# A change to a kernel

A Trainium2 kernel in raw Bass. Each change is traced through the code before it is run; then its result is given, and at the end why.

## The inputs

From the reference program:

~~~python
kernel_name = 'mk_adj_ffn_d2_adj_r2_713ed9'
~~~

The reference program's inputs, by name, type and shape:

~~~text
x: float32 [2048, 128]
adj: int32 [2048, 2048]
L0_gnn_W_gcn: float32 [127, 127]
L0_gnn_W_att: float32 [128, 128]
L0_gnn_a_att: float32 [256, 1]
L0_ffn_weight: float32 [128, 128]
L0_ffn_bias: float32 [128]
L1_gnn_W: float32 [128, 128]
L1_gnn_a: float32 [256, 1]
L1_ffn_Wq_pk: float32 [128, 1024]
L1_ffn_pk_keys: float32 [2, 128, 8, 64]
L1_ffn_Wq: float32 [128, 1024]
L1_ffn_keys_table: float32 [131072, 128]
L1_ffn_values_table: float32 [131072, 128]
L1_ffn_Wo: float32 [1024, 128]
~~~

## The kernel

This version passes the check below. Parts that the changes do not touch are left out, as marked.

~~~python
from contextlib import ExitStack
import concourse.bass as bass
from concourse import mybir
F32 = mybir.dt.float32
BF16 = mybir.dt.bfloat16
I32 = mybir.dt.int32
U32 = mybir.dt.uint32
ALU = mybir.AluOpType
ACT = mybir.ActivationFunctionType
X = mybir.AxisListType.X
P = 128
N = 2048
T = N // P
D = 128
G = 4
GT = T // G
GC = N // G
HEADS = 8
NKEY = 128
TOPK = 16
DK = D // 2
NKV = NKEY * NKEY
# ... lines 23 to 31 left out
LNS_EPS = 1e-8
ALPHA = 0.2
RING = 4
# ... lines 35 to 40 stand in the diff
GROUPS = [(0, 2), (2, 6), (6, 10), (10, 14), (14, 16)]
GROUP_AT = {21: 0, 47: 1, 62: 2}
QUERY_AT = {22: 0, 33: 1, 48: 2, 57: 3}
# ... lines 44 to 52 left out
STAIRS = [(0, 1, 16), (1, 1, 8), (2, 2, 5), (4, 4, 3), (8, 8, 1)]
NCAND = sum(n * w for _, n, w in STAIRS)
# ... lines 55 to 57 left out
    def one(self):
        self.n += 1
        return 1
def build(nc, x_d, adj_d, wg_d, watt_d, aatt_d, wffn_d, bffn_d, wgat_d, agat_d, wpkq_d, pkk_d, table_d, wo_d, out_d):
    with ExitStack() as ctx:
        def sb(name, shape, dt=F32):
            return ctx.enter_context(nc.sbuf_tensor(name, shape, dt))
        def sem(name):
            return ctx.enter_context(nc.semaphore(name))
        ps = ctx.enter_context(nc.psum_tensor("ps", [P, 8, 512], F32))
# ... lines 68 to 70 left out
        ring = sb("ring", [P, RING, TOPK, 2 * D])
# ... lines 72 to 84 left out
        maskb = ring[:, :, :, :].rearrange("p r k c -> p (r k c)").bitcast(BF16).rearrange("p (t n) -> p t n", t=T)
        ptg = work[:, 0:N].rearrange("p (s n) -> p s n", s=4)
        normed = ptg[:, 3, :].rearrange("p (t d) -> p t d", t=4)
        stagedf = staged[:, :, :].bitcast(F32)
        def prow_of(layer, t):
            s = t % ROW_SLOTS[layer]
            return prow[:, s, :] if s < 3 else stagedf[:, s - 3, :]
        kv = work[:, 0:2 * N].rearrange("p (t c) -> p t c", t=T)
        kT = work[:, 2 * N:3 * N]
        prob = work[:, 3 * N:5 * N].rearrange("p (s n) -> p s n", s=2)
        ident = sb("ident", [P, P])
        causal = sb("causal", [P, P])
        iota = sb("iota", [P, NCAND])
# ... lines 98 to 120 left out
        keyd = sb("keyd", [P, 2 * NKEY])
# ... lines 122 to 124 left out
        sim = sb("sim", [P, 2, 2 * NKEY])
        simr = sb("simr", [P, 2, NKEY])
        pos = sb("pos", [P, 2, TOPK], U32)
        half = sb("half", [P, 2, 2, TOPK])
        cand = sb("cand", [P, 2, NCAND])
        candr = sb("candr", [P, NCAND])
        best = sb("best", [P, 2, TOPK])
        bpos = sb("bpos", [P, TOPK], U32)
# ... lines 133 to 150 stand in the diff
        prec = sb("prec", [P, 4])
        oT = sb("oT", [P, P])
        in_w, in_wg, in_fold, in_adj = sem("in_w"), sem("in_wg"), sem("in_fold"), [sem(f"in_adj{i}") for i in range(3)]
        in_x = [sem(f"in_x{i}") for i in range(G)]
        fold_full, fold_sb, norm_ok = sem("fold_full"), sem("fold_sb"), sem("norm_ok")
        u_full, u_copied, squares_ok, elu_ok = sem("u_full"), sem("u_copied"), sem("squares_ok"), sem("elu_ok")
        s_raw, s2c_ok, factor_ok, bias_ok = sem("s_raw"), sem("s2c_ok"), sem("factor_ok"), sem("bias_ok")
        abs_full, sig_ok = sem("abs_full"), sem("sig_ok")
        const_pool = sem("const_pool")
        wg_zero, const_ok, sign_ok = sem("wg_zero"), sem("const_ok"), sem("sign_ok")
        staged_free, dve_done = sem("staged_free"), sem("dve_done")
        to_act, from_act = sem("to_act"), sem("from_act")
        rows_ready, tr_full, tr_sb = sem("rows_ready"), sem("tr_full"), sem("tr_sb")
        prep_sb = sem("prep_sb")
        abs_ready, sgn_full, sgn_sb = sem("abs_ready"), sem("sgn_full"), sem("sgn_sb")
        t_ready, wide_full, s2w_ok = sem("t_ready"), sem("wide_full"), sem("s2w_ok")
        p_ready, p_used, pt_full, pt_sb = sem("p_ready"), sem("p_used"), sem("pt_full"), sem("pt_sb")
        hp_full, hp_free, sums_ok = sem("hp_full"), sem("hp_free"), sem("sums_ok")
        h_full, h_sb, s2_full, s2_sb = sem("h_full"), sem("h_sb"), sem("s2_full"), sem("s2_sb")
        bank7_free, act_ln = sem("bank7_free"), sem("act_ln")
        head_in, head_used, wo_in, wo_used = sem("head_in"), sem("head_used"), sem("wo_in"), sem("wo_used")
        qp_full, qp_sb, sim_full, sim_sb, sim_free = sem("qp_full"), sem("qp_sb"), sem("sim_full"), sem("sim_sb"), sem("sim_free")
# ... lines 173 to 178 stand in the diff
        out_ready, out_done = sem("out_ready"), sem("out_done")
        block = ctx.enter_context(nc.Block())
        @block.sync
        def _(sp):
# ... lines 183 to 191 left out
            def load_head(h):
                sp.dma_start(wpkq[:, :], wpkq_d[h]).then_inc(head_in, 16)
                sp.dma_start(keyd[0:DK, 0:NKEY], pkk_d[h, 0:DK, :]).then_inc(head_in, 16)
                sp.dma_start(keyd[DK:2 * DK, NKEY:2 * NKEY], pkk_d[h, DK:2 * DK, :]).then_inc(head_in, 16)
# ... lines 196 to 198 left out
            with sp.Fori(1, HEADS) as h:
# ... lines 200 to 212 left out
        def _(pool):
            nc.gpsimd.memset(wg, 0.0).then_inc(wg_zero, 1)
            nc.gpsimd.memset(keyd[:, :], 0.0).then_inc(const_pool, 1)
            nc.gpsimd.memset(ident[:, :], 0.0).then_inc(const_pool, 1)
# ... lines 217 to 219 left out
            nc.gpsimd.affine_select(out=ident[:, :], in_=ident[:, :], compare_op=ALU.not_equal, fill=1.0,
# ... lines 221 to 223 left out
            nc.gpsimd.iota(iota[:, :], pattern=[[1, NCAND]], base=0, channel_multiplier=0,
# ... lines 225 to 227 left out
            for g in range(G):
                pool.wait_ge(norm_ok, G + g + 1)
                part = xs[:, g * GT:(g + 1) * GT, :]
                nc.gpsimd.tensor_tensor(part, part, bffn[:, :].unsqueeze(1).to_broadcast([P, GT, D]), ALU.add).then_inc(bias_ok, 1)
            def gather(t):
                pool.wait_ge(rows_full, 1)
                pool.sem_inc(rows_full, -1)
                pool.wait_ge(slot_free, 1)
                pool.sem_inc(slot_free, -1)
# ... lines 237 to 243 stand in the diff
                    gather(t)
        @block.vector
        def _(dve):
# ... lines 247 to 249 left out
            def bc(a, w):
                return a.unsqueeze(2).to_broadcast([P, T, w])
# ... lines 252 to 257 left out
            def variance(lo, hi):
# ... lines 259 to 262 left out
                v.tensor_scalar(S[0][:, lo:hi], mv[:, lo:hi, 1], LN_EPS, None, ALU.add).then_inc(to_act, 1)
            def inverse(lo, hi):
# ... lines 265 to 270 left out
                v.tensor_scalar(tmp, tmp, -0.5, 1.5, ALU.mult, ALU.add).then_inc(dve_done, c.one())
# ... lines 272 to 297 left out
            v.scalar_tensor_tensor(S[4], S[5], 1.0, S[6], ALU.add, ALU.mult).then_inc(dve_done, c.one())
# ... lines 299 to 301 left out
            v.tensor_scalar(wabs[:, :], wabs[:, :], LNS_EPS, None, ALU.add).then_inc(prep_sb, 1)
            dve.wait_ge(squares_ok, G)
            v.tensor_scalar(S[3], S[3], NORM2_MIN, None, ALU.max).then_inc(to_act, 1)
            def tangent_squares(g):
# ... lines 306 to 308 left out
                for i in range(GT):
                    t = g * GT + i
                    v.tensor_tensor_reduce(hB[:, t, 1:D], s2t[:, t, 1:D], s2t[:, t, 1:D], 1.0, 0.0,
                                           ALU.mult, ALU.add, S[10][:, t:t + 1]).then_inc(dve_done, c.one())
            tangent_squares(0)
            ask()
            v.tensor_tensor(S[9], S[5], S[8], ALU.add).then_inc(to_act, 1)
# ... lines 316 to 347 left out
            v.scalar_tensor_tensor(S[7], S[11], ARC_ROOT, S[6], ALU.max, ALU.add).then_inc(to_act, 1)
# ... lines 349 to 364 left out
            def masked(layer, t):
                col = slice(t, t + 1)
                if layer == 0:
# ... lines 368 to 371 left out
                    if t >= ROW_SLOTS[0]:
                        dve.wait_ge(p_used, 1)
                        dve.sem_inc(p_used, -1)
                    v.tensor_tensor_reduce(prow_of(0, t), s2b[:, :], maskb[:, t, :], 1.0, LOWEST,
                                           ALU.add, ALU.max, mrow[:, t:t + 1]).then_inc(dve_done, c.one())
                    dve.wait_ge(dve_done, c.n)
                    v.tensor_tensor(mq[:, col], mrow[:, col], s1[:, col], ALU.add).then_inc(dve_done, c.one())
# ... lines 379 to 387 left out
                row = prow_of(1, t)
                v.tensor_tensor_reduce(row, row, maskb[:, t, :], 1.0, LOWEST,
                                       ALU.add, ALU.max, mrow[:, col]).then_inc(dve_done, c.one())
                dve.wait_ge(dve_done, c.n)
                v.tensor_scalar(nb[:, col], mrow[:, col], -1.0, None, ALU.mult).then_inc(t_ready, 1)
                if t % RING == RING - 1:
                    dve.sem_inc(slot_free, 1)
            def lifted(t):
                if t >= ROW_SLOTS[1]:
                    dve.wait_ge(p_used, 1)
                    dve.sem_inc(p_used, -1)
                v.scalar_tensor_tensor(prow_of(1, t), s2w[:, :], lift[:, t:t + 1], s2b[:, :],
                                       ALU.add, ALU.max).then_inc(dve_done, c.one())
# ... lines 401 to 408 left out
            def rows_done(layer):
                dve.wait_ge(p_used, ROW_SLOTS[layer])
                dve.sem_inc(p_used, -ROW_SLOTS[layer])
# ... lines 412 to 414 left out
            def early_elu_out(g):
                cols = slice(g * GC, (g + 1) * GC)
                ask()
                v.scalar_tensor_tensor(uf[:, cols], hT[:, cols], -1.0, uf[:, cols], ALU.add, ALU.max).then_inc(elu_ok, 1)
# ... lines 419 to 435 left out
            def elu_in(g):
                lo, hi = GROUPS[g]
                part = u[:, lo:hi, :]
# ... lines 439 to 441 left out
                v.tensor_tensor(part, part, rinv[:, lo:hi].unsqueeze(2).to_broadcast([P, hi - lo, D]), ALU.mult).then_inc(dve_done, c.one())
                dve.wait_ge(dve_done, c.n)
                v.tensor_scalar(fin[:, 0:hi - lo, :], part, 0.0, None, ALU.min).then_inc(to_act, 1)
            def elu_out(g):
                lo, hi = GROUPS[g]
                part = fin[:, 0:hi - lo, :]
                ask()
                v.scalar_tensor_tensor(part, part, -1.0, u[:, lo:hi, :], ALU.add, ALU.max).then_inc(dve_done, c.one())
                dve.wait_ge(dve_done, c.n)
                v.tensor_tensor(xs[:, lo:hi, :], xs[:, lo:hi, :], part, ALU.add).then_inc(dve_done, c.one())
# ... lines 452 to 458 left out
                v.tensor_scalar(S[0][:, lo:hi], mv[:, lo:hi, 1], LN_EPS, None, ALU.add).then_inc(to_act, 1)
            def normal(g):
# ... lines 461 to 467 left out
                v.tensor_scalar(tmp, tmp, -0.5, 1.5, ALU.mult, ALU.add).then_inc(dve_done, c.one())
# ... lines 469 to 474 left out
            v.tensor_scalar(S[4], S[3], 1.0, None, ALU.add).then_inc(dve_done, c.one())
# ... lines 476 to 480 left out
            v.scalar_tensor_tensor(S[13], S[7], ARC_ROOT, S[6], ALU.max, ALU.add).then_inc(to_act, 1)
# ... lines 482 to 486 left out
            for g in range(G):
                four = slice(g * GT, (g + 1) * GT)
                v.tensor_tensor(xn[:, four, :], u[:, four, :],
                                S[15][:, four].unsqueeze(2).to_broadcast([P, GT, D]), ALU.mult).then_inc(to_act, 1)
            for g in range(G):
                four = slice(g * GT, (g + 1) * GT)
                ask()
                v.tensor_scalar(hB[:, four, :], xn[:, four, :], 0.5, 0.5, ALU.mult, ALU.add).then_inc(sig_ok, 1)
                if g >= 2:
                    dve.wait_ge(sig_ok, g + 1)
                    for t in range(g * GT, (g + 1) * GT):
                        v.tensor_tensor_reduce(u[:, t, 1:D], hB[:, t, 1:D], hB[:, t, 1:D], 1.0, 0.0,
                                               ALU.mult, ALU.add, S[3][:, t:t + 1]).then_inc(dve_done, c.one())
# ... lines 500 to 511 left out
            for t in range(T):
                v.scalar_tensor_tensor(xs[:, t, 1:D], hB[:, t, 1:D], S[10][:, t:t + 1], xs[:, t, 1:D],
                                       ALU.mult, ALU.add).then_inc(dve_done, c.one())
            ask()
            v.tensor_tensor(xs[:, :, 0], xs[:, :, 0], S[1], ALU.add).then_inc(dve_done, c.one())
# ... lines 517 to 525 left out
            for g in range(G):
                cols = slice(g * GC, (g + 1) * GC)
                dve.wait_ge(abs_full, g + 1)
                v.tensor_scalar(hT[:, cols], hT[:, cols], LNS_EPS, None, ALU.add).then_inc(abs_ready, 1)
            for g in range(G):
# ... lines 531 to 536 left out
                v.tensor_tensor(xsf[:, cols], xsf[:, cols], xnf[:, cols], ALU.add).then_inc(dve_done, c.one())
# ... lines 538 to 553 left out
            def settle():
                dve.wait_ge(dve_done, c.n)
            def find_start(t):
                s = t % 2
                dve.wait_ge(sim_sb, 1)
# ... lines 559 to 565 stand in the diff
                    one = sim[:, s, p * NKEY:(p + 1) * NKEY]
                    v.match_replace(simr[:, p, :], half[:, p, 0, 0:8], one, LOWEST)
                    v.max_index(pos[:, p, 0:8], half[:, p, 0, 0:8], one)
            def find_second(t):
                for p in range(2):
                    v.max(half[:, p, 0, 8:16], simr[:, p, :])
            def find_index(t):
                for p in range(2):
                    v.max_index(pos[:, p, 8:16], half[:, p, 0, 8:16], simr[:, p, :])
            def find_rows(t):
                v.tensor_copy(half[:, 0, 1, :], pos[:, 0, :])
                v.tensor_scalar(half[:, 1, 1, :], pos[:, 1, :], float(NKEY), hoff[:, 0:1], ALU.mult, ALU.add)
            def find_pairs(t):
                at = 0
                for i0, n, w in STAIRS:
                    out = cand[:, :, at:at + n * w].rearrange("p c (i j) -> p c i j", i=n)
                    first = half[:, 0, :, i0:i0 + n].unsqueeze(3).to_broadcast([P, 2, n, w])
                    second = half[:, 1, :, 0:w].unsqueeze(2).to_broadcast([P, 2, n, w])
                    v.tensor_tensor(out, first, second, ALU.add)
                    at += n * w
            def find_best(t):
                v.tensor_copy(cand_ps, cand[:, 1, :])
                v.max(best[:, t % 2, 0:8], cand[:, 0, :])
            def find_best_replace(t):
                v.match_replace(candr[:, :], best[:, t % 2, 0:8], cand[:, 0, :], LOWEST)
                v.max_index(bpos[:, 0:8], best[:, t % 2, 0:8], cand[:, 0, :])
                v.tensor_scalar(nbest[:, t % 2:t % 2 + 1], best[:, t % 2, 0:1], -1.0, None, ALU.mult)
            def find_best_second(t):
# ... lines 594 to 624 stand in the diff
                v.reduce_max(nmax[:, t % 2:t % 2 + 1],
                             ps[:, 4:8, :].rearrange("p b n -> p (b n)")[:, 0:(t + 1) * P], X,
                             negate=True).then_inc(nmax_full, 1)
            def add_out_1(t):
                dve.wait_ge(proj_full, 1)
                dve.sem_inc(proj_full, -1)
                v.reciprocal(prec[:, t % 4:t % 4 + 1], psum_row[:, t % 4:t % 4 + 1])
            def add_out_2(t):
                if t == T - 1:
# ... lines 634 to 764 stand in the diff
            lift_in(1)
            masked(1, 1)
# ... lines 767 to 776 left out
            find_halves(0)
            find_all(0)
            masked(1, 9)
            masked(1, 10)
            find_halves(1)
            find_all(1)
            weigh(0)
# ... lines 784 to 790 left out
            find_halves(2)
            find_all(2)
            weigh(1)
            elu_in(2)
            masked(1, 15)
            elu_out(2)
            find_halves(3)
# ... lines 798 to 832 stand in the diff
            dve.wait_ge(s_full, 1)
            dve.sem_inc(s_full, -1)
            v.reduce_max(npart[:, 1:2], ps[:, 7, :], X, negate=True)
            v.drain()
            v.tensor_tensor(nmax[:, 1:2], npart[:, 0:1], npart[:, 1:2], ALU.min).then_inc(nmax_full, 1)
            add_out_1(T - 2)
            v.drain()
            add_out_2(T - 2)
            add_out_1(T - 1)
            v.drain()
            v.scalar_tensor_tensor(xs[:, T - 1, :], ps[:, 1, P:2 * P], prec[:, 3:4], xs[:, T - 1, :],
                                   ALU.mult, ALU.add).then_inc(out_ready, 1)
        @block.scalar
        def _(act):
# ... lines 847 to 861 left out
            def turned(reader):
                for g in range(G):
                    act.wait_ge(tr_full, 1)
                    act.sem_inc(tr_full, -1)
                    s.activation(aT[:, g * GC:(g + 1) * GC], ps[:, g, :], ACT.Copy).then_inc(reader, 1)
# ... lines 867 to 892 left out
            def turned(g):
                act.wait_ge(tr_full, 1)
                act.sem_inc(tr_full, -1)
                s.activation(aT[:, g * GC:(g + 1) * GC], ps[:, g, :], ACT.Copy).then_inc(tr_sb, 1)
            def squares(g, of, out, to):
                for i in range(GT):
                    t = g * GT + i
                    ins = s.activation(to[:, t, 1:D], of(t), ACT.Square, accum_out=out[:, t:t + 1])
# ... lines 901 to 903 left out
            s.activation(fold[:, 0, :], ps[:, 4, 0:P], ACT.Copy).then_inc(fold_sb, 1)
            norm_roots()
            act.wait_ge(fold_full, 2)
            s.activation(wga, ps[:, 5, 0:P], ACT.Copy)
            s.activation(work[:, 2 * N + D:2 * N + 3 * D], ps[:, 5, P:3 * P], ACT.Copy).then_inc(fold_sb, 1)
            for g in range(G):
                turned(g)
                if g == 0:
                    act.wait_ge(fold_full, 3)
                    s.activation(w12[:, :, :].rearrange("p l k -> p (l k)"), ps[:, 6, 0:4], ACT.Copy).then_inc(fold_sb, 1)
# ... lines 914 to 932 left out
            for t in range(T):
                ins = s.activation(hB[:, t, :], ps[:, 4 + t // GT, t % GT * P:(t % GT + 1) * P], ACT.Copy, scale=S[9][:, t:t + 1])
                if t % GT == GT - 1:
                    ins.then_inc(h_sb, 1)
            def attend(layer):
                def turned_probs(n):
                    act.wait_ge(pt_full, 1)
                    act.sem_inc(pt_full, -1)
                    s.activation(ptg[:, n % 3, :], ps[:, TURN_BANKS[n % 3], :], ACT.Copy).then_inc(pt_sb, 1)
                def probs(t):
                    row = prow_of(layer, t)
                    act.wait_ge(t_ready, 1)
                    act.sem_inc(t_ready, -1)
                    s.activation(row, row, ACT.Exp, bias=nb[:, t:t + 1],
# ... lines 947 to 985 left out
            def summed(t):
                act.wait_ge(hp_full, 1)
                act.sem_inc(hp_full, -1)
                s.activation(u[:, t, :], ps[:, OUT_BANKS[1][t % len(OUT_BANKS[1])], 0:D], ACT.Copy).then_inc(sums_ok, 1)
# ... lines 990 to 1002 left out
            def group_out(g):
# ... lines 1004 to 1006 left out
                s.activation(aT[:, lo * P:hi * P], ps[:, 7, 0:(hi - lo) * P], ACT.Copy).then_inc(bank7_free, 1)
            def query_out():
                act.wait_ge(qp_full, 1)
                act.sem_inc(qp_full, -1)
                s.activation(qpk[:, :], ps[:, 7, 0:P], ACT.Copy).then_inc(qp_sb, 1)
            def sim_out(t):
                act.wait_ge(sim_full, 1)
                act.sem_inc(sim_full, -1)
                s.activation(sim[:, t % 2, :], ps[:, 7, 2 * P:4 * P], ACT.Copy).then_inc(sim_sb, 1)
                s.activation(qT[:, t % 8, :], ps[:, 7, P:2 * P], ACT.Copy, scale=QSCALE).then_inc(bank7_free, 1)
            def exp_best(t):
                act.wait_ge(best_ready, 1)
# ... lines 1019 to 1024 stand in the diff
                    early_exp(3)
                act.wait_ge(elu_ok, g + 1)
# ... lines 1027 to 1053 left out
            for w in range(G):
                act.wait_ge(wide_full, G + w + 1)
                s.activation(s2w[:, w * GC:(w + 1) * GC], s2b[:, w * GC:(w + 1) * GC], ACT.Copy, scale=ALPHA).then_inc(s2w_ok, 1)
            for g in range(G):
                act.wait_ge(h_full, 1)
                act.sem_inc(h_full, -1)
                s.activation(hBf[:, g * GC:(g + 1) * GC], ps[:, ROW_BANKS[g], :], ACT.Copy).then_inc(h_sb, 1)
# ... lines 1061 to 1066 stand in the diff
                rows_in(g)
                group_out(g)
            def project_out(t):
                act.wait_ge(qp_full, 1)
                act.sem_inc(qp_full, -1)
                s.activation(qpk[:, :], ps[:, 2, 0:P], ACT.Copy)
                s.activation(qT[:, t % 8, :], ps[:, 2, P:2 * P], ACT.Copy, scale=QSCALE).then_inc(qp_sb, 1)
# ... lines 1074 to 1077 left out
                s.activation(sim[:, t % 2, :], ps[:, 3, 0:2 * P], ACT.Copy).then_inc(sim_sb, 1)
            def softmax(t):
                act.wait_ge(nmax_full, 1)
                act.sem_inc(nmax_full, -1)
                L = (t + 1) * P
                s.activation(prob[:, t % 2, 0:L], ps[:, 4:8, :].rearrange("p b n -> p (b n)")[:, 0:L], ACT.Exp,
                             bias=nmax[:, t % 2:t % 2 + 1], accum_out=psum_row[:, t % 4:t % 4 + 1]).then_inc(prob_full, 1)
# ... lines 1085 to 1090 stand in the diff
                    act.sem_inc(pt_full, -1)
                    s.activation(pts[:, (parity + b) % 2, 0:n * P], ps[:, 2 + (parity + b) % 2, 0:n * P],
                                 ACT.Copy).then_inc(pt_sb, 1)
                act.wait_ge(ot_full, 1)
                act.sem_inc(ot_full, -1)
                s.activation(oT[:, :], ps[:, 1, 0:P], ACT.Copy).then_inc(ot_sb, 1)
            def key_out(t):
                act.wait_ge(kt_full, 1)
                act.sem_inc(kt_full, -1)
                s.activation(kT[:, t * P:(t + 1) * P], ps[:, 2, 0:P], ACT.Copy).then_inc(kt_sb, 1)
            def step(t, first, last):
                if not (last and t >= T - AHEAD + 1):
# ... lines 1103 to 1110 stand in the diff
                    return
# ... lines 1112 to 1119 stand in the diff
                for t in range(T):
                    step(t, False, False)
            for t in range(T):
                step(t, False, True)
            softmax(T - 1)
            turned_out(T - 1, PARITY[T - 1])
        @block.tensor
        def _(pe):
            m = nc.tensor
            def turn(g, passes):
                pe.wait_ge(norm_ok, passes * G + g + 1)
                for i in range(GT):
                    ins = m.transpose(ps[:, g, i * P:(i + 1) * P], xn[:, g * GT + i, :], ident[:, :])
# ... lines 1133 to 1135 left out
            m.transpose(ps[:, 4, 0:P], wg, ident[:, :]).then_inc(fold_full, 1)
# ... lines 1137 to 1140 left out
            m.transpose(ps[:, 5, 2 * P:3 * P], wgat[:, :], ident[:, :]).then_inc(fold_full, 1)
# ... lines 1142 to 1165 left out
            def widen(g):
                for i in range(GT):
                    t = g * GT + i
                    ins = m.matmul(ps[:, WIDE_BANKS[g], i * P:(i + 1) * P], s2c[:, t:t + 1].to_broadcast([P, P]), ident[:, :],
# ... lines 1170 to 1180 left out
            def attend(layer):
                blocks = [(t, b) for t in range(T) for b in range(T // 4)]
                banks = len(OUT_BANKS[layer])
                def turn_probs(n):
# ... lines 1185 to 1188 left out
                    row = prow_of(layer, t)
                    for i in range(4):
                        j = 4 * b + i
                        ins = m.transpose(ps[:, TURN_BANKS[n % 3], i * P:(i + 1) * P], row[:, j * P:(j + 1) * P], ident[:, :])
                    ins.then_inc(pt_full, 1)
                def sum_probs(n):
# ... lines 1195 to 1203 left out
                    for i in range(4):
# ... lines 1205 to 1207 left out
                        if b == 1 and i == 0:
                            ins.then_inc(p_used, 1)
# ... lines 1210 to 1233 left out
            def group(g):
# ... lines 1235 to 1240 left out
                for i in range(hi - lo):
                    ins = m.transpose(ps[:, 7, i * P:(i + 1) * P], normed[:, i, :], ident[:, :])
# ... lines 1243 to 1274 left out
            def direct(g):
                pe.wait_ge(tr_sb, 1)
                pe.sem_inc(tr_sb, -1)
                m.matmul(ps[:, g, :], w12[:, 1, 1:2].to_broadcast([P, P]), aT[:, g * GC:(g + 1) * GC],
# ... lines 1279 to 1298 left out
                direct(g)
            own_terms(0)
            own_terms(1)
# ... lines 1302 to 1310 stand in the diff
            pe.sem_inc(bank7_free, -1)
            def project(t):
                if t == 0:
# ... lines 1314 to 1318 left out
                m.matmul(ps[:, 2, 0:P], wpkq[:, 0:D], cols, start=True, stop=True)
                m.matmul(ps[:, 2, P:2 * P], wpkq[:, D:2 * D], cols, start=True, stop=True).then_inc(qp_full, 1)
                pe.wait_ge(qp_sb, 1)
                pe.sem_inc(qp_sb, -1)
                m.matmul(ps[:, 3, 0:2 * P], qpk[:, :], keyd[:, :], start=True, stop=True).then_inc(sim_full, 1)
            def turn_keys(t):
                pe.wait_ge(kv_full, 1)
                pe.sem_inc(kv_full, -1)
                m.transpose(ps[:, 2, 0:P], kv[:, t, 0:D], ident[:, :]).then_inc(kt_full, 1)
            def scores(t):
                pe.wait_ge(kt_sb, 1)
                pe.sem_inc(kt_sb, -1)
                past_scores(t)
                own_scores(t)
# ... lines 1333 to 1337 left out
            def own_scores(t):
                own = ps[:, 4 + t // 4, t * P % 512:t * P % 512 + P]
                m.matmul(own, ident[:, :], causal[:, :], start=True, stop=False)
                m.matmul(own, qT[:, t % 8, :], kT[:, t * P:(t + 1) * P], start=False, stop=True).then_inc(s_full, 1)
            def exponentials():
                pe.wait_ge(prob_full, 1)
                pe.sem_inc(prob_full, -1)
            def values(t, parity, key=None):
                last = t // 4
                def turn_probs(b):
                    for j in range(4 * b, min(4 * b + 4, t + 1)):
                        ins = m.transpose(ps[:, 2 + (parity + b) % 2, j % 4 * P:(j % 4 + 1) * P],
                                          prob[:, t % 2, j * P:(j + 1) * P], ident[:, :])
                    ins.then_inc(pt_full, 1)
                turn_probs(0)
                pe.wait_ge(bank1_free, 1)
                pe.sem_inc(bank1_free, -1)
                for b in range(last + 1):
                    if b < last and not (key and b == 1):
                        turn_probs(b + 1)
                    pe.wait_ge(pt_sb, 1)
                    pe.sem_inc(pt_sb, -1)
                    for j in range(4 * b, min(4 * b + 4, t + 1)):
# ... lines 1361 to 1366 stand in the diff
                        own_scores(key)
                        turn_probs(b + 1)
                ins.then_inc(ot_full, 1)
                if t == 0:
                    pe.wait_ge(wo_in, 16)
                    pe.sem_inc(wo_in, -16)
# ... lines 1373 to 1402 stand in the diff
def kernel(x, adj, L0_gnn_W_gcn, L0_gnn_W_att, L0_gnn_a_att, L0_ffn_weight, L0_ffn_bias, L1_gnn_W, L1_gnn_a,
           L1_ffn_Wq_pk, L1_ffn_pk_keys, L1_ffn_Wq, L1_ffn_keys_table, L1_ffn_values_table, L1_ffn_Wo):
    import numpy as np
    import concourse.bacc as bacc
    from concourse.bass_utils import run_bass_kernel_spmd
    wpk = np.asarray(L1_ffn_Wq_pk).reshape(D, 2, HEADS, DK).transpose(2, 0, 1, 3).reshape(HEADS, D, 2 * DK)
    wq = np.asarray(L1_ffn_Wq).reshape(D, HEADS, D).transpose(1, 0, 2)
    arrays = {
# ... lines 1411 to 1419 left out
        "w_pkq": np.concatenate([wpk, wq], axis=2),
        "pk_keys": np.asarray(L1_ffn_pk_keys).transpose(2, 0, 3, 1).reshape(HEADS, 2 * DK, NKEY),
        "table": np.concatenate([np.asarray(L1_ffn_keys_table), np.asarray(L1_ffn_values_table)], axis=1),
        "w_o": np.asarray(L1_ffn_Wo).reshape(HEADS, D, D),
# ... lines 1424 to 1431 left out
~~~

## The check

Each version is built for the chip and then run in the instruction-level simulator with its race detector on. The run must end, and the outputs must be finite and agree with the reference within bounds. A version can fail by a data race, a semaphore race, a deadlock, NaN or inf, wrong values, a read of memory that it has not written, or a refusal by the build. The simulator fills memory that was never written with NaN and refuses most reads of bytes that still belong to an earlier tile.

## Change 1, to the kernel above

~~~diff
--- before.py
+++ after.py
@@ -35,6 +35,7 @@
 QUARTERS = 4
 QK = TOPK // QUARTERS
 AHEAD = 4
+ROWS = 2 * RING
 ROW_SLOTS = (3, 6)
 OUT_BANKS = ((0, 1, 5, 6), (1, 5, 6))
 TURN_BANKS = (2, 3, 4)
@@ -133,18 +134,20 @@
         bposf = sb("bposf", [P, TOPK])
         pick = sb("pick", [P, TOPK, NCAND])
         rowf = sb("rowf", [P, TOPK])
-        rows = sb("rows", [P, RING, TOPK], U32)
+        rows = sb("rows", [P, ROWS, TOPK], U32)
         nbest = sb("nbest", [P, 2])
         wexp = sb("wexp", [P, 2, TOPK])
         wsum = sb("wsum", [P, 2])
         wrec = sb("wrec", [P, 2])
         wgt = sb("wgt", [P, 4, TOPK])
         hoff = sb("hoff", [P, 1])
-        acc = sb("acc", [P, 2, 2 * D])
         fin = sb("fin", [P, 4, D])
-        acc_ps = ps[:, 0, 0:2 * D]
+        kv_ps = ps[:, 0, 0:2 * D]
         iota_ps = ps[:, 0, 2 * D:2 * D + NCAND]
-        cand_ps = ps[:, 0, 3 * D:3 * D + NCAND]
+        cand_ps = ps[:, 0, 2 * D + NCAND:2 * D + 2 * NCAND]
+        ident_ps = ps[:, 0, 3 * D:4 * D]
+        def diag(t):
+            return stagedf[:, 1 + t % 2, :].rearrange("p (k n) -> p k n", k=TOPK)
         nmax = sb("nmax", [P, 2])
         npart = sb("npart", [P, 2])
         psum_row = sb("psum_row", [P, 4])
@@ -173,6 +176,7 @@
         best_ready, wexp_ready, rows_full = sem("best_ready"), sem("wexp_ready"), sem("rows_full")
         gathered = [[sem(f"gathered{i}_{q}") for q in range(QUARTERS)] for i in range(RING)]
         slot_free, last_in = sem("slot_free"), sem("last_in")
+        diag_ready, sum_full = sem("diag_ready"), sem("sum_full")
         kv_full, kt_full, kt_sb = sem("kv_full"), sem("kt_full"), sem("kt_sb")
         s_full, nmax_full, prob_full = sem("s_full"), sem("nmax_full"), sem("prob_full")
         ot_full, ot_sb, proj_full, bank1_free = sem("ot_full"), sem("ot_sb"), sem("proj_full"), sem("bank1_free")
@@ -237,7 +241,7 @@
                 for k in range(TOPK):
                     nc.gpsimd.indirect_dma_start(
                         ring[:, t % RING, k, :], None, table_d,
-                        bass.IndirectOffsetOnAxis(ap=rows[:, t % RING, k:k + 1], axis=0),
+                        bass.IndirectOffsetOnAxis(ap=rows[:, t % ROWS, k:k + 1], axis=0),
                     ).then_inc(last_in if t == T - 1 and k == TOPK - 1 else gathered[t % RING][k // QK], 16)
             with pool.Fori(0, HEADS):
                 for t in range(T):
@@ -559,7 +563,7 @@
                 dve.sem_inc(sim_sb, -1)
                 dve.sem_inc(sim_free, 1)
                 v.max(half[:, 0, 0, 0:8], sim[:, s, 0:NKEY])
-                v.max(half[:, 1, 0, 0:8], sim[:, s, NKEY:2 * NKEY]).then_inc(dve_done, c.one())
+                v.max(half[:, 1, 0, 0:8], sim[:, s, NKEY:2 * NKEY])
             def find_replace(t):
                 s = t % 2
                 for p in range(2):
@@ -594,31 +598,28 @@
                 v.max(best[:, t % 2, 8:16], candr[:, :]).then_inc(best_ready, 1)
             def find_best_index(t):
                 v.tensor_copy(bposf[:, 0:8], bpos[:, 0:8])
-                v.max_index(bpos[:, 8:16], best[:, t % 2, 8:16], candr[:, :]).then_inc(dve_done, c.one())
+                v.max_index(bpos[:, 8:16], best[:, t % 2, 8:16], candr[:, :])
             def look_up_1(t):
-                v.tensor_copy(bposf[:, 8:16], bpos[:, 8:16]).then_inc(dve_done, c.one())
+                v.tensor_copy(bposf[:, 8:16], bpos[:, 8:16])
             def look_up_2(t):
                 v.tensor_tensor(pick[:, :, :], bposf[:, :].unsqueeze(2).to_broadcast([P, TOPK, NCAND]),
-                                iota_ps.unsqueeze(1).to_broadcast([P, TOPK, NCAND]), ALU.is_equal).then_inc(dve_done, c.one())
+                                iota_ps.unsqueeze(1).to_broadcast([P, TOPK, NCAND]), ALU.is_equal)
             def look_up_3(t):
                 v.tensor_tensor(pick[:, :, :], pick[:, :, :],
-                                cand_ps.unsqueeze(1).to_broadcast([P, TOPK, NCAND]), ALU.mult).then_inc(dve_done, c.one())
+                                cand_ps.unsqueeze(1).to_broadcast([P, TOPK, NCAND]), ALU.mult)
             def look_up_4(t):
-                v.tensor_reduce(rowf[:, :], pick[:, :, :], X, ALU.add).then_inc(dve_done, c.one())
+                v.tensor_reduce(rowf[:, :], pick[:, :, :], X, ALU.add)
             def look_up_5(t):
-                v.tensor_copy(rows[:, t % RING, :], rowf[:, :]).then_inc(rows_full, 1)
+                v.tensor_copy(rows[:, t % ROWS, :], rowf[:, :]).then_inc(rows_full, 1)
             def weigh_1(t):
                 dve.wait_ge(wexp_ready, 1)
                 dve.sem_inc(wexp_ready, -1)
                 v.reciprocal(wrec[:, t % 2:t % 2 + 1], wsum[:, t % 2:t % 2 + 1])
             def weigh_2(t):
                 v.tensor_scalar(wgt[:, t % 4, :], wexp[:, t % 2, :], wrec[:, t % 2:t % 2 + 1], None, ALU.mult)
-            def sum_rows(t, k):
-                row, w = ring[:, t % RING, k, :], wgt[:, t % 4, k:k + 1]
-                if k == 0:
-                    return v.tensor_scalar(acc_ps, row, w, None, ALU.mult)
-                out = acc_ps if k < TOPK - 1 else kv[:, t, :] if t > 0 else acc[:, 0, :]
-                return v.scalar_tensor_tensor(out, row, w, acc_ps, ALU.mult, ALU.add)
+            def spread(t):
+                v.tensor_tensor(diag(t), ident_ps.unsqueeze(1).to_broadcast([P, TOPK, P]),
+                                wgt[:, t % 4, :].unsqueeze(2).to_broadcast([P, TOPK, P]), ALU.mult).then_inc(diag_ready, 1)
             def score_max(t):
                 dve.wait_ge(s_full, 1)
                 dve.sem_inc(s_full, -1)
@@ -634,131 +635,62 @@
                     dve.sem_inc(wo_used, 1)
                 v.scalar_tensor_tensor(xs[:, t, :], ps[:, 1, P:2 * P], prec[:, t % 4:t % 4 + 1], xs[:, t, :],
                                        ALU.mult, ALU.add).then_inc(bank1_free, 1)
-            def landed(h, t, q):
-                per = [16 * (QK - (q == QUARTERS - 1 and s == T - 1)) for s in range(t % RING, T, RING)]
-                dve.wait_ge(gathered[t % RING][q], h * sum(per) + sum(per[:t // RING + 1]))
-            def sum_even(t, k):
-                sum_rows(t, k).then_inc(dve_done, c.one())
-            def sum_odd(t, k):
-                settle()
-                sum_rows(t, k).then_inc(dve_done, c.one())
-                settle()
             def find_halves(t):
                 find_start(t)
                 if t == 0:
                     v.tensor_copy(iota_ps, iota[:, :])
-                settle()
+                    v.tensor_copy(ident_ps, ident[:, :])
+                v.drain()
                 for f in (find_replace, find_second, find_index):
                     f(t)
                     v.drain()
             def find_all(t):
-                for f in (find_rows, find_pairs, find_best, find_best_replace, find_best_second):
+                for f in (find_rows, find_pairs, find_best, find_best_replace, find_best_second,
+                          find_best_index, look_up_1, look_up_2, look_up_3, look_up_4):
                     f(t)
                     v.drain()
-                for f in (find_best_index, look_up_1, look_up_2, look_up_3, look_up_4):
-                    f(t)
-                    settle()
                 look_up_5(t)
-            def step(h, t, first, last):
+            def step(t, first, last):
                 a = (t + AHEAD) % T
-                find = not (last and t >= T - AHEAD)
-                prev = not (first and t == 0)
+                begun = not (first and t == 0)
+                find = begun and not (last and t >= T - AHEAD)
                 out = not (first and t < 2)
-                weigh = not (last and t >= T - AHEAD + 1)
+                weigh = begun and not (last and t >= T - AHEAD + 1)
                 if t == T - AHEAD and find:
                     v.tensor_scalar(hoff[:, :], hoff[:, :], float(NKV), None, ALU.add)
                 if find:
                     find_start(a)
-                settle()
-                if last and t == T - 1:
-                    score_max(t - 1)
-                landed(h, t, 0)
-                sum_even(t, 0)
+                if out:
+                    add_out_1((t - 2) % T)
+                v.drain()
                 if find:
                     find_replace(a)
                 if out:
-                    add_out_1((t - 2) % T)
-                if t == 1:
-                    v.tensor_copy(kv[:, 0, :], acc[:, 0, :]).then_inc(kv_full, 1)
-                sum_odd(t, 1)
-                sum_even(t, 2)
-                if out:
                     add_out_2((t - 2) % T)
+                v.drain()
                 if find:
                     find_second(a)
-                if prev and (t - 1) % T < 8:
+                if begun:
                     score_max((t - 1) % T)
-                sum_odd(t, 3)
-                landed(h, t, 1)
-                sum_even(t, 4)
+                if not (last and t == T - 1):
+                    spread((t + 1) % T)
+                v.drain()
                 if find:
                     find_index(a)
-                if prev and (t - 1) % T >= 8 and not (last and t == T - 1):
-                    score_max((t - 1) % T)
-                sum_odd(t, 5)
-                sum_even(t, 6)
-                if find:
-                    find_rows(a)
                 if weigh:
                     weigh_1((t + AHEAD - 1) % T)
-                sum_odd(t, 7)
-                landed(h, t, 2)
-                sum_even(t, 8)
-                if find:
-                    find_pairs(a)
+                v.drain()
                 if weigh:
                     weigh_2((t + AHEAD - 1) % T)
-                sum_odd(t, 9)
-                sum_even(t, 10)
                 if find:
-                    find_best(a)
-                sum_odd(t, 11)
-                landed(h, t, 3)
-                sum_even(t, 12)
-                if find:
-                    find_best_replace(a)
-                sum_odd(t, 13)
-                sum_even(t, 14)
-                if find:
-                    find_best_second(a)
-                if t == T - 1:
-                    dve.wait_ge(last_in, h * 16 + 16)
-                settle()
-                if t == 0:
-                    sum_rows(t, TOPK - 1).then_inc(dve_done, c.one())
-                    settle()
-                else:
-                    sum_rows(t, TOPK - 1).then_inc(kv_full, 1)
+                    find_all(a)
+                if last and t == T - 1:
                     v.drain()
-                dve.sem_inc(slot_free, 1)
-                if find:
-                    find_best_index(a)
-                    settle()
-                    look_up_1(a)
-                    settle()
-                    look_up_2(a)
-                    settle()
-                    look_up_3(a)
-                    settle()
-                    look_up_4(a)
-                    settle()
-                    look_up_5(a)
-                if last and t == T - 1:
-                    settle()
                     dve.sem_inc(out_ready, 1)
             def weigh(t):
                 weigh_1(t)
                 v.drain()
                 weigh_2(t)
-            def sum_half(t, part):
-                for k in range(8 * part, 8 * part + 8):
-                    if k % QK == 0:
-                        landed(0, t, k // QK)
-                    settle()
-                    sum_rows(t, k).then_inc(dve_done, c.one())
-                settle()
-                if part == 1:
-                    dve.sem_inc(slot_free, 1)
             dve.sem_inc(sim_free, 1)
             dve.sem_inc(bank1_free, 1)
             masked(1, 0)
@@ -798,35 +730,28 @@
             normal(2)
             elu_in(3)
             find_all(3)
+            dve.wait_ge(p_used, 1)
+            dve.sem_inc(p_used, -1)
+            spread(0)
+            weigh(2)
+            find_halves(4)
             elu_out(3)
-            sum_half(0, 0)
+            find_all(4)
             normal(3)
             elu_in(4)
-            weigh(2)
             elu_out(4)
-            sum_half(0, 1)
             normal(4)
-            rows_done(1)
-            find_halves(4)
-            find_all(4)
-            settle()
-            dve.sem_inc(dve_done, -c.n)
-            c.n = 0
+            dve.wait_ge(p_used, ROW_SLOTS[1] - 1)
+            dve.sem_inc(p_used, -(ROW_SLOTS[1] - 1))
             weigh(AHEAD - 1)
-            settle()
-            for t in range(1, T):
-                step(0, t, True, False)
-            settle()
-            dve.sem_inc(dve_done, -c.n)
-            c.n = 0
-            with dve.Fori(1, HEADS - 1) as h:
+            v.drain()
+            for t in range(T):
+                step(t, True, False)
+            with dve.Fori(1, HEADS - 1):
                 for t in range(T):
-                    step(h, t, False, False)
-                settle()
-                dve.sem_inc(dve_done, -c.n)
-                c.n = 0
+                    step(t, False, False)
             for t in range(T):
-                step(HEADS - 1, t, False, True)
+                step(t, False, True)
             dve.wait_ge(s_full, 1)
             dve.sem_inc(s_full, -1)
             v.reduce_max(npart[:, 0:1], ps[:, 4:7, :].rearrange("p b n -> p (b n)"), X, negate=True)
@@ -1019,6 +944,11 @@
                 act.sem_inc(best_ready, -1)
                 s.activation(wexp[:, t % 2, :], best[:, t % 2, :], ACT.Exp, bias=nbest[:, t % 2:t % 2 + 1],
                              accum_out=wsum[:, t % 2:t % 2 + 1]).then_inc(wexp_ready, 1)
+            def kv_out(t):
+                act.wait_ge(sum_full, 1)
+                act.sem_inc(sum_full, -1)
+                act.sem_inc(slot_free, 1)
+                s.activation(kv[:, t, :], kv_ps, ACT.Copy).then_inc(kv_full, 1)
             attend(0)
             for g in range(G):
                 if g == 3:
@@ -1061,6 +991,7 @@
             attend(1)
             query_out()
             sim_out(AHEAD)
+            kv_out(0)
             for g in (3, 4):
                 elu_exp(g)
                 norm_root(*GROUPS[g])
@@ -1085,6 +1016,7 @@
             def turned_out(t, parity, key=None):
                 for b in range(t // 4 + 1):
                     if key and b == 2:
+                        kv_out(key)
                         key_out(key)
                     n = min(4, t + 1 - 4 * b)
                     act.wait_ge(pt_full, 1)
@@ -1103,8 +1035,6 @@
                     exp_best((t + AHEAD - 1) % T)
                 if not (last and t >= T - AHEAD - 1):
                     project_out((t + AHEAD + 1) % T)
-                if t == 1:
-                    key_out(0)
                 if last and t == T - 1:
                     softmax(t - 1)
                     turned_out(t - 1, PARITY[t - 1], t)
@@ -1112,8 +1042,8 @@
                 if not (first and t == 0):
                     softmax((t - 1) % T)
                     turned_out((t - 1) % T, PARITY[(t - 1) % T])
-                if t > 0:
-                    key_out(t)
+                    kv_out(t)
+                key_out(t)
             for t in range(T):
                 step(t, True, False)
             with act.Fori(1, HEADS - 1):
@@ -1302,9 +1232,25 @@
             for g in range(G):
                 rows_out(g)
             operands_ready()
+            def landed(h, t, q):
+                per = [16 * (QK - (q == QUARTERS - 1 and s == T - 1)) for s in range(t % RING, T, RING)]
+                pe.wait_ge(gathered[t % RING][q], h * sum(per) + sum(per[:t // RING + 1]))
+            def sums(h, t, quarters):
+                for q in quarters:
+                    if q == 0:
+                        pe.wait_ge(diag_ready, 1)
+                        pe.sem_inc(diag_ready, -1)
+                    landed(h, t, q)
+                    for k in range(q * QK, (q + 1) * QK):
+                        if t == T - 1 and k == TOPK - 1:
+                            pe.wait_ge(last_in, h * 16 + 16)
+                        ins = m.matmul(kv_ps, diag(t)[:, k, :], ring[:, t % RING, k, :], start=(k == 0), stop=(k == TOPK - 1))
+                    if q == QUARTERS - 1:
+                        ins.then_inc(sum_full, 1)
             attend(1)
             query(AHEAD)
             similar()
+            sums(0, 0, range(QUARTERS))
             group(3)
             group(4)
             pe.wait_ge(bank7_free, 1)
@@ -1361,6 +1307,7 @@
                         ins = m.matmul(ps[:, 1, 0:P], kv[:, j, D:2 * D], pts[:, (parity + b) % 2, j % 4 * P:(j % 4 + 1) * P],
                                        start=(j == 0), stop=(j == t))
                     if key and b == 1:
+                        sums(HEADS - 1, key, (QUARTERS - 1,))
                         turn_keys(key)
                         pe.wait_ge(kt_sb, 1)
                         pe.sem_inc(kt_sb, -1)
@@ -1373,30 +1320,31 @@
                 pe.wait_ge(ot_sb, 1)
                 pe.sem_inc(ot_sb, -1)
                 m.matmul(ps[:, 1, P:2 * P], oT[:, :], wo[:, :], start=True, stop=True).then_inc(proj_full, 1)
-            def step(t, first, last):
+            def step(h, t, first, last):
                 if not (last and t >= T - AHEAD - 1):
                     project((t + AHEAD + 1) % T)
-                if t == 1:
+                if first and t == 0:
                     turn_keys(0)
                     scores(0)
-                if not (first and t == 0):
-                    exponentials()
+                    return
+                sums(h, t, (0,))
+                exponentials()
                 if last and t == T - 1:
                     past_scores(t).then_inc(s_full, 1)
+                    sums(h, t, (1, 2))
                     values(t - 1, PARITY[t - 1], t)
                     return
-                if not (first and t == 0):
-                    values((t - 1) % T, PARITY[(t - 1) % T])
-                if t > 0:
-                    turn_keys(t)
-                    scores(t)
+                values((t - 1) % T, PARITY[(t - 1) % T])
+                sums(h, t, (1, 2, 3))
+                turn_keys(t)
+                scores(t)
             for t in range(T):
-                step(t, True, False)
-            with pe.Fori(1, HEADS - 1):
+                step(0, t, True, False)
+            with pe.Fori(1, HEADS - 1) as h:
                 for t in range(T):
-                    step(t, False, False)
+                    step(h, t, False, False)
             for t in range(T):
-                step(t, False, True)
+                step(HEADS - 1, t, False, True)
             exponentials()
             values(T - 1, PARITY[T - 1])
 PARITY = [sum(s // 4 + 1 for s in range(t)) % 2 for t in range(T)]
~~~

### Trace

1. The diff, hunk by hunk.
 - `ROWS = 2 * RING` = 8; `rows` grows to 8 slots.
 - `acc` and `acc_ps` go. `kv_ps` is bank 0 columns 0:256, `cand_ps` moves, `ident_ps` is new, and `diag(t)` is `stagedf[:, 1 + t % 2, :]`.
 - New semaphores are `diag_ready` and `sum_full`. The gather indexes `rows[:, t % ROWS]`.
 - `find_*` and `look_up_*` lose `dve_done` increments in favour of `v.drain()`. `sum_rows` is replaced by `spread`.
 - The vector `step` loses `landed`, all sums, the `kv_full` increments and the `slot_free` increment. The prologue is reordered around `spread(0)`.
 - ScalarE gains `kv_out`, in the prologue, in `step`, and in `turned_out` when `key` is set.
 - TensorE gains `landed` and `sums`, and its `step` takes `h`.

2. Layout of bank 0. NCAND = 16 + 8 + 10 + 12 + 8 = 54. `kv_ps` is 0:256, `iota_ps` 256:310, `cand_ps` 310:364, `ident_ps` 384:512. All fit in 512 and none overlap. `rows` adds 256 bytes and `acc` frees 2 KiB, so space shrinks.

3. Operands. `spread` reads `ident_ps` from PSUM and `wgt` from SBUF, one PSUM tensor input, with an SBUF output of [P,16,128] = 2048 columns. The matmul takes a 128x128 fp32 stationary and a 128x256 moving operand, within one bank. Diagonal times row block, summed over k, gives the weighted sum. `ident_ps` is written in `find_halves(0)`, with drains before `spread(0)`. Legal and initialised.

4. Does `diag` overwrite probability rows still in use? Layer 1 has 6 slots, and slots 4 and 5 are `stagedf` 1 and 2. The rows t = 6..15 consume ten `p_used` counts, for rows 0..9. `spread(0)` first takes an eleventh (row 10, the last in slot 4). `spread(1)` runs after the remaining five, covering row 11. Closed.

5. Does `spread(t+1)` overwrite `diag(t-1)` while TensorE reads it? In the vector `step(t)`, `score_max(t-1)` waits `s_full`, incremented by `own_scores(t-1)`, issued after the last matmul of `sums(t-1)`. The Trainium skill (TensorE page) says matmuls complete in program order. In the first step 0 there is no such wait, but `spread(1)` writes a slot with no earlier sum. Closed.

6. `kv_ps` across rows: `sums(t)` starts after `turn_keys(t-1)`, which waited `kv_full` from the ScalarE copy of `kv_ps`. For row 0, `kv_out(0)` precedes `turn_keys(0)`. The write of `kv[:, 0, :]` overlaps `ptg` slot 0, but `sum_full` comes after all `attend(1)` matmuls. At a head boundary `sums(h, 0, (1, 2, 3))` follows `values(15)`, so the old `kv` row 0 is no longer read. Closed.

7. Ring and index reuse. `kv_out` increments `slot_free` after `sum_full`, so a gather overwrites a slot only after its last matmul. At DVE step t, `look_up_5(t+4)` writes the slot of rows t-4. `sums(t-4)` waited for those gathers, and `score_max(t-1)` is later than that sum. For (t, q) = (15, 3), `landed` expects one transfer fewer and `last_in` supplies it, with `h * 16 + 16`. Closed.

8. Deadlock. First step: TensorE does `project(5)`, `turn_keys(0)`, `scores(0)`; ScalarE does `key_out(0)`; DVE does `spread(1)`. Step 1: TensorE `sums(1, 0)` has its diagonal, then `exponentials()` waits for `softmax(0)`, which waits for `score_max(0)` in DVE step 1. `values(0)`, the remaining sums, `kv_out(1)` and `key_out(1)` match. A middle trip, t = 7, has the same pairing. In the last step TensorE runs quarter 3 and `turn_keys(15)` at b = 1 after its `pt_sb`; ScalarE runs `kv_out`, `key_out` at the head of b = 2, after copying b = 1. Counts balance. The guard over `exp_best` is unchanged. `weigh(3)` precedes step 0, and DVE skips weighing in the first t = 0, so counts remain 3, then 4 onward.

9. Removed settles: the helpers are now separated by `v.drain()`. Within `step`, `find_replace`, `find_second` and `find_index` each have a drain between, and `weigh_1` and `weigh_2` too. `spread(t+1)` reads `wgt[(t+1) % 4]`, written two steps earlier. Closed.

10. Bank 0 by engine. Before the change, in this phase, `acc_ps`, `iota_ps` and `cand_ps` were all VectorE's, and `OUT_BANKS[1]` is (1, 5, 6) without 0. Now TensorE writes it (`m.matmul(kv_ps, ...)`), ScalarE reads it (`s.activation(kv[:, t, :], kv_ps, ACT.Copy)`), and VectorE reads and writes it: `v.tensor_copy(cand_ps, cand[:, 1, :])`, `look_up_2` from `iota_ps`, `look_up_3` from `cand_ps`, `spread` from `ident_ps`. Does anything keep them apart in time?

11. Prologue. TensorE after `attend(1)`: `query(4)`, `similar()`, `sums(0, 0, range(4))`. Its waits are `diag_ready` = 1 from `spread(0)` and the gathers of row 0. VectorE after `spread(0)`: `weigh(2)`, `find_halves(4)` (waits `sim_sb`), `elu_out(3)` (asks ScalarE, which is behind `kv_out(0)`), `find_all(4)`. Here `elu_out(3)` can order `find_all(4)` after `kv_out(0)` is issued, and so after the matmuls. Whether the ScalarE copy is finished depends on `ask()`'s increment, attached to a later activation on the FIFO queue. This spot probably closes.

12. Steady trip, t = 5. VectorE: after `score_max(4)` comes `spread(6)`, then drains, `find_index(9)`, and `find_all(9)` with its `cand_ps` write and the `look_up` reads. TensorE: `sums(0, 5, (0,))` waits only `diag_ready` of `spread(5)` and `landed`. It then waits `prob_full`, which follows `score_max(4)`, runs `values(4)`, then `sums(0, 5, (1, 2, 3))`, twelve matmuls into bank 0. No wait links those twelve to `spread(6)` or `find_all(9)`: TensorE waits for `prob_full`, `pt_sb`, `bank1_free`, `ot_sb` and gathers. `bank1_free` comes from `add_out_2(3)`, earlier in the same DVE step. VectorE's next wait on TensorE is in step 6. So both engines access bank 0, all partitions, in one unordered window. `kv_out(5)` on ScalarE is likewise unordered with the look-up reads.

13. Do disjoint columns rescue it? The Trainium skill's PSUM page says no: any two of TensorE, ScalarE and VectorE on one bank and quadrant at the same time raise a collision, disjoint columns included, reads against reads too. All four quadrants are touched here. Printed code elsewhere is consistent with this care: `values` waits `bank1_free` before writing bank 1 columns 0:P, while `add_out_2` reads only P:2P.

14. Values otherwise. `start=True` at k = 0 clears bits and not data, so `iota_ps`, `cand_ps` and `ident_ps` survive, and VectorE writes do not touch bits. Without a bank check the numbers would be right.

15. Weighing: buffers, counts and semaphores close. The single fault found is the unordered sharing of bank 0 by `sums`, `kv_out` and VectorE's `spread`/`find_all`, recurring at nearly every step. The forecast is a race report for a PSUM bank conflict. The doubt is whether disjoint columns are reported by the detector.

Verdict before the run: it fails with a data race (chance of passing: 32 in 100).

### Result

The version failed with a data race.

~~~text
PsumBankConflict: PSUM bank conflict (core 0): PE WRITE(ps) and the earlier DVE READ(ps) both use PSUM bank 0, partitions 0-31, and nothing orders them: the earlier instruction is DVE instruction #737 and engine PE is only synchronized with DVE instructions through #727.
Prior Instruction I-2283 : DVE TensorTensor out=[dt.float32@staged_set+2048:[[6144, 128], [1, 2048]]] in=[dt.float32@ps_set+384:[[4096, 128], [0, 16], [1, 128]], dt.float32@wgt_set+32:[[64, 128], [1, 16], [0, 128]]] op=AluOpType.mult  update:S[diag_ready]++1
Current Instruction I-9013 :  PE Matmult wait:S[gathered1_0]>=64 out=[dt.float32@ps_set:[[4096, 128], [1, 256]]] in=[dt.float32@ring_set+4096:[[16384, 128], [1, 256]], dt.float32@staged_set+4096:[[6144, 128], [1, 128]]] start_tensor_calc=True stop_tensor_calc=False tile_size=(128, 128) tile_position=(0, 0) 
~~~

## Trying a fix

Steps 10 to 13 found this. DVE #737 is `spread(2)`, reading `ident_ps` at bank 0 column 384. The PE matmul is quarter 0 of `sums(0, 1, (0,))`, waiting `gathered1_0>=64` and writing `kv_ps`. `iota_ps` and `cand_ps` share that fault, so all three operands need SBUF.

~~~diff
--- before.py
+++ after.py
@@ -144,7 +144,4 @@
         fin = sb("fin", [P, 4, D])
         kv_ps = ps[:, 0, 0:2 * D]
-        iota_ps = ps[:, 0, 2 * D:2 * D + NCAND]
-        cand_ps = ps[:, 0, 2 * D + NCAND:2 * D + 2 * NCAND]
-        ident_ps = ps[:, 0, 3 * D:4 * D]
         def diag(t):
             return stagedf[:, 1 + t % 2, :].rearrange("p (k n) -> p k n", k=TOPK)
@@ -589,5 +586,4 @@
                     at += n * w
             def find_best(t):
-                v.tensor_copy(cand_ps, cand[:, 1, :])
                 v.max(best[:, t % 2, 0:8], cand[:, 0, :])
             def find_best_replace(t):
@@ -604,8 +600,8 @@
             def look_up_2(t):
                 v.tensor_tensor(pick[:, :, :], bposf[:, :].unsqueeze(2).to_broadcast([P, TOPK, NCAND]),
-                                iota_ps.unsqueeze(1).to_broadcast([P, TOPK, NCAND]), ALU.is_equal)
+                                iota[:, :].unsqueeze(1).to_broadcast([P, TOPK, NCAND]), ALU.is_equal)
             def look_up_3(t):
                 v.tensor_tensor(pick[:, :, :], pick[:, :, :],
-                                cand_ps.unsqueeze(1).to_broadcast([P, TOPK, NCAND]), ALU.mult)
+                                cand[:, 1, :].unsqueeze(1).to_broadcast([P, TOPK, NCAND]), ALU.mult)
             def look_up_4(t):
                 v.tensor_reduce(rowf[:, :], pick[:, :, :], X, ALU.add)
@@ -619,5 +615,5 @@
                 v.tensor_scalar(wgt[:, t % 4, :], wexp[:, t % 2, :], wrec[:, t % 2:t % 2 + 1], None, ALU.mult)
             def spread(t):
-                v.tensor_tensor(diag(t), ident_ps.unsqueeze(1).to_broadcast([P, TOPK, P]),
+                v.tensor_tensor(diag(t), ident[:, :].unsqueeze(1).to_broadcast([P, TOPK, P]),
                                 wgt[:, t % 4, :].unsqueeze(2).to_broadcast([P, TOPK, P]), ALU.mult).then_inc(diag_ready, 1)
             def score_max(t):
@@ -638,7 +634,4 @@
             def find_halves(t):
                 find_start(t)
-                if t == 0:
-                    v.tensor_copy(iota_ps, iota[:, :])
-                    v.tensor_copy(ident_ps, ident[:, :])
                 v.drain()
                 for f in (find_replace, find_second, find_index):
~~~

Bank 0 is then used only by TensorE and ScalarE in this phase, ordered by `sum_full` and `kv_full`. The sources already lie in SBUF, `cand[:, 1, :]` stays intact until the next `find_pairs`, and no semaphore count or allocation changes. Both inputs of each changed instruction start at partition 0. The remaining risk is a second race in the reordered prologue, or a left-out use of a removed name; neither looks likely. Chance of passing: 83 in 100.

The patched version passed the check.

It was not run on a chip. The run confirms that no other reported fault lay behind the bank conflict; the `iota_ps` and `cand_ps` hunks were not tested alone. The patch cures the sharing by placement and adds no wait, so the overlap of sums and spreads stays. It gives up the PSUM constants. "all three operands need SBUF" is too strong: waits between the engines could also serve. Another bank for `kv_ps` is no simple way out, since banks 1 to 7 are all in use in this phase.

## Why change 1 failed

The deciding rule, in the message and in the Trainium skill's PSUM page, goes by bank and 32-partition quadrant, whatever the columns. The waits that `sums` makes before quarter 0 are `diag_ready`, met by the spread of the step before, and the gathers; neither follows the later spread. The waits of `project`, which comes before it in the same step, are partly left out, but the message shows that none reaches `spread(2)`: TensorE is synchronized only through DVE #727. In the earlier kernel the printed `acc_ps`, `iota_ps` and `cand_ps` accesses were all VectorE's.

A chip could give wrong results if the two accesses overlap in time: the PSUM page measures `PSUM_COLLISION`, status 1004, and wrong data for colliding reads, disjoint columns included. This kernel was not run on one.

The trace in hindsight. Steps 10, 12 and 13 decided it, and they hold. Step 12 blamed "twelve matmuls" of quarters 1 to 3 at t = 5; that window is unordered as well, but the pair reported is earlier, in quarter 0 of row 1. Step 12 had already listed the two waits of quarter 0 without drawing that conclusion. The result settles the doubt of step 15: the checker does report disjoint columns. Step 14's "Without a bank check the numbers would be right" is too broad: on a chip, reads that collide mostly return wrong data, check or no check. Step 11 leaned on left-out lines (`ask()`). The ScalarE half, `kv_out(5)` against the look-up reads, was not reported; the patched version removes it too, since VectorE's finds and spreads no longer touch bank 0.

To carry over. When work moves to another engine but its PSUM tensor stays where it was, list every engine's access to that bank, constants parked there included, and find an order, by one wait or a chain of them, for each pair of accesses by two different engines that share a 32-partition quadrant of it, whatever the columns.
